# A change to a kernel

A Trainium2 kernel in raw Bass for eight cores. Each change is traced through the code before it is run; then its result is given, and at the end why.

## The inputs

From the reference program:

~~~python
kernel_name = 'mk_sandwich_d1_jaxref_4096_1839da'
def setup_inputs(seed: int = 0):
    np.random.seed(seed)
    _w = jnp.asarray
    def _L0_attn_setup():
        import math
        import jax, jax.numpy as jnp
        import numpy as np
        NUM_HEADS = 32
        HIDDEN = 4096
        HEAD_DIM = HIDDEN // NUM_HEADS
        NEG_INF = -1e+30
        def _alibi_slopes(n: int) -> jnp.ndarray:
            cp2 = 2 ** math.floor(math.log2(n))
            base = 2.0 ** (-2.0 ** (-(math.log2(cp2) - 3)))
            slopes = base ** np.arange(1, cp2 + 1, dtype=np.float64)
            if cp2 != n:
                extra_base = 2.0 ** (-2.0 ** (-(math.log2(2 * cp2) - 3)))
                rem = min(cp2, n - cp2)
                extra = extra_base ** np.arange(1, 1 + 2 * rem, 2, dtype=np.float64)
                slopes = np.concatenate([slopes, extra])
            return jnp.asarray(slopes, dtype=jnp.float32)
        key = jax.random.key(seed)
        k1, k2, k3 = jax.random.split(key, 3)
        B, S = (2, 2048)
        hidden_states = jax.random.normal(k1, (B, S, HIDDEN), dtype=jnp.float32)
        Wqkv = jax.random.normal(k2, (HIDDEN, NUM_HEADS * HEAD_DIM + 2 * HEAD_DIM), dtype=jnp.float32) * 0.02
        Wo = jax.random.normal(k3, (HIDDEN, HIDDEN), dtype=jnp.float32) * 0.02
        return {'hidden_states': hidden_states, 'Wqkv': Wqkv, 'Wo': Wo}
    _L0_attn_in = _L0_attn_setup()
    def _L0_ffn_setup():
        import jax, jax.numpy as jnp
        import numpy as np
        import math
        D = 4096
        TOKENS = (4, 2048)
        P = 0.8
        def conn_dense(kernel, x):
            w = jnp.where(kernel, jnp.asarray(1.0, x.dtype), jnp.asarray(-1.0, x.dtype))
            return x @ w
        def ei_dense(x, kernel, scale, p):
            in_dim = x.shape[-1]
            ne = round(in_dim * p)
            x_exc = x[..., :ne]
            x_inh = x[..., ne:]
            xx = jnp.concatenate([x_exc, -p / (1.0 - p) * x_inh], axis=-1)
            return scale * conn_dense(kernel, xx)
        key = jax.random.key(seed)
        ks = jax.random.split(key, 4)
        x = jax.random.normal(ks[0], (*TOKENS, D), dtype=jnp.float32)
        k0 = jax.random.bernoulli(ks[1], 0.5, (D, D))
        k1 = jax.random.bernoulli(ks[2], 0.5, (D, D))
        k2 = jax.random.bernoulli(ks[3], 0.5, (D, D))
        s = jnp.asarray(1.0 / math.sqrt(D), dtype=jnp.float32)
        return {'x': x, 'k0': k0, 's0': s, 'k1': k1, 's1': s, 'k2': k2, 's2': s}
    _L0_ffn_in = _L0_ffn_setup()
    _d = {
        "L0_attn_hidden_states": _L0_attn_in["hidden_states"],
        "L0_attn_Wqkv": _L0_attn_in["Wqkv"],
        "L0_attn_Wo": _L0_attn_in["Wo"],
        "L0_ffn_k0": _L0_ffn_in["k0"],
        "L0_ffn_s0": _L0_ffn_in["s0"],
        "L0_ffn_k1": _L0_ffn_in["k1"],
        "L0_ffn_s1": _L0_ffn_in["s1"],
        "L0_ffn_k2": _L0_ffn_in["k2"],
        "L0_ffn_s2": _L0_ffn_in["s2"],
    }
    _x0 = _d["L0_attn_hidden_states"]
    _d["L0_attn_hidden_states"] = jax.random.normal(jax.random.fold_in(jax.random.key(seed), 1), (8, 2048, 4096), dtype=_x0.dtype)
    del _x0
    return _d
~~~

## The kernel

This version passes the check below. Parts that the changes do not touch are left out, as marked.

~~~python
import math
import contextlib
import numpy as np
import ml_dtypes
import concourse.bass as bass
import concourse.mybir as mybir
from concourse.bass_utils import run_bass_kernel_spmd
F32 = mybir.dt.float32
BF16 = mybir.dt.bfloat16
U8 = mybir.dt.uint8
U32 = mybir.dt.uint32
F8 = mybir.dt.float8e4
AF = mybir.ActivationFunctionType
ALU = mybir.AluOpType
D = 4096
S = 2048
# ... lines 17 to 19 left out
TB = 512
# ... lines 21 to 30 left out
ROT = (0, 1, 7)
G3 = ((0, 1), (2, 3), (4, 5))
KIB = 512
# ... lines 34 to 48 stand in the diff
    return [float(np.float32(base ** (h + 1))) for h in range(NH)]
SLOPES = _slopes()
def _tier(h):
# ... lines 52 to 58 left out
def _subtiles(h, qq, kt):
    qs = max(0, kt * 128 - qq * 512)
# ... lines 61 to 83 left out
ORDER = [("qkv", 0), ("wo", 0),
         ("qkv", 1), ("f1", 0), ("f2", 0), ("f3", 0), ("wo", 1),
         ("qkv", 2), ("f1", 1), ("f2", 1), ("f3", 1), ("wo", 2),
# ... lines 87 to 108 stand in the diff
for _st in ORDER:
    if _st in LN_AT:
        LNI[LN_AT[_st]] = len(LNI)
XUSE = [(0, 0, tl) for tl in range(4)]
for _st in ORDER:
    if _st in LN2_AT:
        XUSE += [(2, LN2_AT[_st], tl) for tl in LN_ORDER[2]]
    if _st in LN_AT:
        _k, _i = LN_AT[_st]
        XUSE += [(_k, _i, tl) for tl in LN_ORDER[_k]]
XUSE += [(2, 3, tl) for tl in range(4)]
XI = {use: n for n, use in enumerate(XUSE)}
N1 = {use: n for n, use in enumerate([x for x in XUSE if x[0] == 1])}
N2 = {use: n for n, use in enumerate([x for x in XUSE if x[0] == 2])}
X_POOL = ([(1, 3, tl) for tl in LN_ORDER[1]]
          + [(2, 2, tl) for tl in range(4)] + [(2, 3, tl) for tl in range(4)])
# ... lines 125 to 131 stand in the diff
_use = {}
for _st in ORDER:
    for _m in range(NPIECES[_st]):
        _key = (1 if _st[0] in ("qkv", "wo") else 0, (BASE[_st] + _m) % NS)
        _use[_key] = _use.get(_key, 0) + 1
# ... lines 137 to 143 left out
for _st in ORDER:
# ... lines 145 to 148 left out
    if _st in LN2_AT:
        RQ["f", LN2_AT[_st]] = len(RQ)
    if _st in LN_AT:
        _k, _i = LN_AT[_st]
# ... lines 153 to 155 left out
def zrow(kind, i, tl):
    return 4 * LNI[kind, i] + LN_ORDER[kind].index(tl)
# ... lines 158 to 161 left out
def y_off(i, tl):
    if i == 0:
        return Y0[tl]
    return h_base(i) + (tl % 2) * HP + (2 + 2 * (tl // 2)) * SLOT
# ... lines 166 to 172 left out
ATT_TAIL = 7
def att_due(i):
    out = {}
# ... lines 176 to 182 stand in the diff
        m = j * 890 // (n + ATT_TAIL)
        out.setdefault((m // per, m % per), []).append(j)
    return out
ATT_BASE = {}
_j = 0
for _i in range(4):
    ATT_BASE[_i] = _j
# ... lines 190 to 196 stand in the diff
        return [6 + 6 * n for n in range(4)], [4 + 6 * n for n in range(4)]
    if stage[0] == "qkv":
        return [7 + 7 * n for n in range(4)], [5 + 7 * n for n in range(4)]
    return [6 + 6 * n for n in range(4)], [4 + 6 * n for n in range(4)]
def build_program():
    nc = bass.Bass("TRN2", target_bir_lowering=False)
    x_h = nc.dram_tensor("x", [S, D], F32, kind="ExternalInput").ap()
    wq_h = nc.dram_tensor("wq", [34, 128, D], F32, kind="ExternalInput").ap()
    wo_h = nc.dram_tensor("wo", [32, 128, D], F32, kind="ExternalInput").ap()
# ... lines 206 to 214 left out
    x1_h = nc.dram_tensor("x1sp", [S, D], F32, kind="Internal").ap()
# ... lines 216 to 221 left out
    def sbt(name, shape, dt):
        return ctx.enter_context(nc.sbuf_tensor(name, shape, dt))
    big = sbt("big", [128, 144 * KIB], BF16)
# ... lines 225 to 227 left out
    xf = sbt("xf", [128, D], F32)
# ... lines 229 to 244 left out
    rsy = sbt("rsy", [128, 4], F32)
# ... lines 246 to 252 left out
    pb = [ctx.enter_context(nc.psum_tensor(f"pb{n}", [128, 512], F32))
# ... lines 254 to 256 left out
    def sem(name):
        return ctx.enter_context(nc.semaphore(name))
# ... lines 259 to 262 left out
    sPc = sem("sPc")
    sEvA = sem("sEvA")
# ... lines 265 to 278 left out
    sRs = sem("sRs")
    sZN = sem("sZN")
    sTr = sem("sTr")
# ... lines 282 to 287 stand in the diff
    sOUT = [[sem("sOUTS0"), sem("sOUTS1")], [sem("sOUTP0"), sem("sOUTP1")]]
    sWB = [sem(f"sWB{n}") for n in range(NS)]
    sRaw = [sem(f"sRaw{n}") for n in range(4)]
# ... lines 291 to 307 left out
    def piece(n):
        return ring[:, (n % NS) * 1024:(n % NS) * 1024 + 1024]
    def piece8(n):
# ... lines 311 to 323 stand in the diff
            :, :, slot * SLOT + c * 128:slot * SLOT + (c + 1) * 128]
    def op_tile(base, slot, hp, c):
        lo = base + hp * HP + slot * SLOT + c * 128
        return big[:, lo:lo + 128]
    def op_half(base, slot, hp):
        lo = base + hp * HP + slot * SLOT
        return big[:, lo:lo + SLOT]
    def ytm(i, tl, lo, hi):
        return big[:, y_off(i, tl) + lo:y_off(i, tl) + hi]
# ... lines 333 to 343 stand in the diff
            slot = (0, 3)[tl // 2] if r < 2 else (1, 2)[tl // 2]
            lo = h_base(i) + (tl % 2) * HP + slot * SLOT + (r % 2) * 1024
# ... lines 346 to 352 stand in the diff
    def raw(u):
        return big[:, RAW[u % 4]:RAW[u % 4] + 4 * KIB].bitcast(U32)
    def code(u):
        return big[:, CODE[u % 4]:CODE[u % 4] + 4 * KIB].bitcast(U32)
# ... lines 357 to 377 left out
        def wait_ge(self, s, v):
            if v > self.seen.get(id(s), 0):
                self.seen[id(s)] = v
                self.e.wait_ge(s, v)
    def w8_unit(u, lo, hi):
# ... lines 383 to 387 left out
                uu // 8, :, (uu % 8) // 2]
        at = (uu % 2) * 1024
# ... lines 390 to 398 stand in the diff
                    ).then_inc(sRaw[u % 4], 16)
    def code_store(e, u):
# ... lines 401 to 418 left out
    def x_load(e, use):
        kind, i, tl = use
        u = XI[use]
        r0 = i * TB + tl * 128
        src = x1_h if kind == 2 else x_h
        for hf in range(2):
# ... lines 425 to 441 stand in the diff
        for hf in range(2):
            if kind == 1:
                e.wait_ge(sX1, 2 * N1[use] + hf + 1)
                e.dma_start(out=x1_h[r0:r0 + 128, hf * 2048:(hf + 1) * 2048],
                            in_=xf[:, hf * 2048:(hf + 1) * 2048]
                            ).then_inc(sX1S[x_queue(use)][hf], 16)
            if kind == 2:
                e.wait_ge(sO2, 2 * N2[use] + hf + 1)
                e.dma_start(out=out_h[r0:r0 + 128, hf * 2048:(hf + 1) * 2048],
                            in_=row(use)[:, hf * 2048:(hf + 1) * 2048]
                            ).then_inc(sOUT[x_queue(use)][hf], 16)
    with ctx:
        with nc.Block() as blk:
            @blk.sync
            def _(sy):
                for dst, src in ((idt[:], id_h), (onr[:], onr_h),
                                 (tri[:], tri_h), (cs[:], cs_h), (eb[:], eb_h),
                                 (sv1[:], sv_h)):
                    sy.dma_start(out=dst, in_=src).then_inc(sCon, 16)
            @blk.tensor
            def _(t):
# ... lines 463 to 466 left out
            def _(v):
# ... lines 468 to 476 left out
        with nc.Block() as blk:
            @blk.gpsimd
            def _(gp):
                gw = Once(gp)
                def ring_load(stage):
                    kind, i = stage
                    for m in range(NPIECES[stage]):
                        n = BASE[stage] + m
                        p, q = m // 4, m % 4
                        if kind == "qkv":
                            src = (wqb_h if i else wq_h)[QKV_ORDER[p]]
                        else:
# ... lines 489 to 496 stand in the diff
                                gp.wait_ge(sWB[n % NS], 16 * back_count(n - NS))
                        gp.dma_start(out=piece(n), in_=src[:, q * 1024:(q + 1) * 1024]
                                     ).then_inc(sW[1][n % NS], 16)
                def copy(c):
                    gp.dma_start(out=wob_h[c], in_=wo_h[c]).then_inc(sCpO[c // 8], 16)
                ring_load(("qkv", 0))
                ring_load(("wo", 0))
                written_back(gp, BACK)
# ... lines 505 to 512 stand in the diff
                ring_load(("qkv", 3))
                ring_load(("wo", 3))
                for use in X_POOL[:8]:
                    x_load(gp, use)
                    x_store(gp, use)
                for use in X_POOL[8:]:
                    if use == (2, 3, 3):
                        gw.wait_ge(sPc, BASE["f3", 3])
# ... lines 521 to 523 left out
                for hf in range(2):
                    gp.wait_ge(sOUT[0][hf], 16 * 8)
                    gp.wait_ge(sOUT[1][hf], 16 * 8)
            @blk.sync
            def _(sy):
                sw = Once(sy)
                def ring_load(stage):
                    kind, i = stage
                    layer = FFN.index(kind)
                    for m in range(112):
                        n = BASE[stage] + m
                        sw.wait_ge(sPc, n - NS + 1)
# ... lines 536 to 541 left out
                def write_back(stage, p):
                    dst = wqb_h[QKV_ORDER[p]]
                    for q in range(4):
                        n = BASE[stage] + 4 * p + q
                        sy.wait_ge(sW[1][n % NS], 16 * LAND[n][1])
                        sy.dma_start(out=dst[:, q * 1024:(q + 1) * 1024],
                                     in_=piece(n)).then_inc(sWB[n % NS], 16)
                for tl in range(4):
                    for hf in range(2):
                        sy.dma_start(
                            out=row((0, 0, tl))[:, hf * 2048:(hf + 1) * 2048],
# ... lines 553 to 569 stand in the diff
                    made_store(sy, u)
                    if u + 2 < N_UNITS:
                        code_store(sy, u + 2)
                    if u == N_UNITS - 12:
                        x_load(sy, (2, 0, 0))
# ... lines 575 to 590 left out
            def _(t):
                tw = Once(t)
                free = {}
                def bank(b):
                    if b in free:
                        tw.wait_ge(*free[b])
                    return pb[b]
                def landed(n):
                    tw.wait_ge(sW[LAND[n][0]][n % NS], 16 * LAND[n][1])
                def pv(i, j):
                    h, kt = att_steps(i)[j]
                    qs, wd, _ = _subtiles(h, i, kt)
                    g = ATT_BASE[i] + j
                    hh = i * NH + h
                    tw.wait_ge(sEXP, g + 1)
# ... lines 606 to 621 left out
                def back(i, h):
                    hh = i * NH + h
                    tw.wait_ge(sATe, 2 * hh + 2)
# ... lines 625 to 629 left out
                def att(i, j):
                    steps = att_steps(i)
                    n = len(steps)
                    if 2 <= j < n + 2:
                        pv(i, j - 2)
                    if 5 <= j < n + 5 and steps[j - 5][1] == 4 * i + 3:
                        back(i, steps[j - 5][0])
                    if j >= n:
                        return
# ... lines 639 to 649 stand in the diff
                    L = zrow(kind, i, tl)
                    tw.wait_ge(sZN, L + 1)
                    src = zn(kind, i, tl)
                    for r in quarters:
# ... lines 654 to 659 left out
                        m.then_inc(sTr, 1)
                        free[b] = (sTev, 4 * L + r + 1)
                def beside(stage, p, r):
                    if stage in LN_AT:
                        kind, i = LN_AT[stage]
# ... lines 665 to 674 stand in the diff
                                landed(BASE[stage] + 4 * p + q)
                            for tl in range(4):
                                for c in range(32):
# ... lines 678 to 708 stand in the diff
                        for g in range(4):
                            p = 4 * s + g
                            if s == 0:
                                tw.wait_ge(sATv, i * NH + 8 * (g + 1))
                            for tl in range(4):
                                b = (4 * s + tl) % 6
                                if g == 0:
                                    bank(b)
                                for ii in range(8):
                                    c = g * 8 + ii
                                    n = BASE[stage] + 4 * p + ii // 2
                                    if ii % 2 == 0:
# ... lines 721 to 727 stand in the diff
                                        m.then_inc(sPc, 1)
                                if g == 3:
                                    free[b] = (sEvA, EVAB[stage] + 4 * s + tl + 1)
                                beside(stage, p, tl)
                def ready(stage, k, c, q0):
                    if q0 is None:
                        return
                    if k == 0 and c == 0:
                        tw.wait_ge(sOp, 3 * (q0 + 12) + 3)
                    if k == 0 and c > 12:
                        tw.wait_ge(sOp, 3 * (q0 + c) + 1)
                    if k == 1 and c == 14:
                        tw.wait_ge(sOp, 3 * (q0 + 14) + 3)
                    if k == 1 and c == 15:
                        tw.wait_ge(sOp, 3 * (q0 + 15) + 2)
                    if k == 2 and c == 15:
                        tw.wait_ge(sOp, 3 * (q0 + 15) + 3)
                def hidden(stage, src, q0, due, ai, off):
                    for p in range(16):
                        q = QB[stage] + p
                        a, b, g = (ROT[(q + x) % 3] for x in range(3))
                        for k in range(7):
# ... lines 750 to 753 left out
                            elif k == 3:
                                tw.wait_ge(sM2, q + 1)
                            else:
                                tw.wait_ge(sVd, 6 * q + (1, 2, 3)[k - 4])
                            landed(n)
                            for c in range(16):
# ... lines 760 to 767 left out
                                if c == 15:
                                    m.then_inc(sPc, 1)
# ... lines 770 to 774 left out
                def plain_ready(layer, c):
                    if c < 16:
                        tw.wait_ge(sE0, 16 * layer + c + 1)
# ... lines 778 to 834 left out
                def last(i, src, q0):
                    stage = ("f3", i)
                    for j in range(4):
                        jj = JB[stage] + j
                        grp = [G3[(jj + x) % 3] for x in range(3)]
                        for k in range(7):
# ... lines 841 to 844 left out
                            for q4 in range(4):
# ... lines 846 to 863 left out
                                m.then_inc(sPc, 1)
# ... lines 865 to 870 left out
                due, ai = {}, None
                for stage in ORDER:
                    kind, i = stage
                    if kind == "qkv":
                        tw.wait_ge(sTev, 16 * (LNI[0, i] + 1))
# ... lines 876 to 879 left out
                    elif stage == ("f1", 0):
                        tw.wait_ge(sTev, 4 * (zrow(1, 0, 3) + 1))
# ... lines 882 to 886 left out
                    elif kind == "f1":
                        tw.wait_ge(sSum, 2 * i)
                        ai = ATT_AT.get(stage)
                        due = att_due(ai) if ai else {}
# ... lines 891 to 898 left out
            def _(v):
                vw = Once(v)
                def codes(u):
                    vw.wait_ge(sRaw[u % 4], 16 * (u // 4 + 1))
                    if u == 0:
                        vw.wait_ge(sTr, 4 * (zrow(1, 0, 3) + 1))
                    if u >= 4:
                        vw.wait_ge(sUsed, u - 3)
                        vw.wait_ge(sCSt[u % 4], 16 * (u // 4))
# ... lines 908 to 910 left out
                def unit_sums(u):
                    r = raw(u)
# ... lines 913 to 919 stand in the diff
                                    r4[:, 0:1, :].broadcast_to([128, 3, 256]),
                                    ALU.bitwise_xor)
# ... lines 922 to 950 left out
                def plain_out(tile):
                    layer, p = tile // 32, tile % 32 // 2
                    vw.wait_ge(sUsed, 2 * (tile // 2) + 2)
# ... lines 954 to 962 left out
                def plain_stats(j, b):
                    vw.wait_ge(sY0, 8 * j + b + 1)
# ... lines 965 to 975 left out
                def normalise(use):
                    kind, i, tl = use
                    L = zrow(*use)
                    vw.wait_ge(sRs, RQ["x", kind, i, tl] + 1)
                    if L > 1:
                        vw.wait_ge(sTr, 4 * (L - 1))
                    v.tensor_scalar(zn(kind, i, tl), row(use), mvx[:, L % 2, 0:1],
# ... lines 983 to 990 stand in the diff
                def ln0(i):
                    for tl in LN_ORDER[0]:
                        use = (0, i, tl)
                        landed_row(use)
                        row_stats(use)
                        yield
                        normalise(use)
                        yield
# ... lines 999 to 1006 left out
                def ln1(i):
                    vw.wait_ge(sRs, RQ["y", i] + 1)
                    v.scalar_tensor_tensor(c1[:, i, :], mvy[:, :, 0], -1.0,
                                           rsy[:, :], ALU.mult, ALU.mult)
                    for n, tl in enumerate(LN_ORDER[1]):
                        use = (1, i, tl)
# ... lines 1013 to 1021 stand in the diff
                        row_stats(use)
                        yield
                        normalise(use)
                        yield
                        if n == 2 and i > 0:
                            vw.wait_ge(sTev, 4 * (zrow(1, i, 2) + 1))
                            sums(i, 0)
                            yield
                    if i > 0:
                        vw.wait_ge(sTev, 4 * (zrow(1, i, 3) + 1))
                        sums(i, 1)
                        yield
                def ln2(i):
                    vw.wait_ge(sRs, RQ["f", i] + 1)
# ... lines 1036 to 1044 left out
                    for tl in range(4):
                        use = (2, i, tl)
                        for hf in range(2):
                            if i == 3:
                                vw.wait_ge(sEnd[tl], 32)
                            else:
                                vw.wait_ge(sXL[x_queue(use)][hf], 16 * x_count(use))
                            lo, hi = hf * 2048, (hf + 1) * 2048
                            part = row(use)[:, lo:hi]
# ... lines 1054 to 1065 left out
                def att_side(i, j):
                    steps = att_steps(i)
                    n = len(steps)
                    if j < n:
                        h, kt = steps[j]
                        g = ATT_BASE[i] + j
                        if kt >= 4 * i:
                            vw.wait_ge(sST, g + 1)
# ... lines 1074 to 1076 left out
                    if 2 <= j < n + 2 and steps[j - 2][1] in (4 * i + 1, 4 * i + 3):
# ... lines 1078 to 1080 left out
                        vw.wait_ge(sPV, ATT_BASE[i] + j - 1)
                        if hh >= 2:
                            vw.wait_ge(sAT, hh - 1)
                        v.reciprocal(rec[:, 2 * z:2 * z + 2], pb[PV0 + z][:, 128::256])
                        v.drain()
                        for x in range(2):
                            m = v.tensor_scalar(
                                AN[:, hh % 2, 2 * z + x, :],
                                pb[PV0 + z][:, 256 * x:256 * x + 128],
                                rec[:, 2 * z + x:2 * z + x + 1], None, ALU.mult)
                        m.then_inc(sATe, 1)
                    if 6 <= j < n + 6 and steps[j - 6][1] == 4 * i + 3:
# ... lines 1093 to 1099 stand in the diff
                    layer = FFN.index(stage[0])
                    a, b, g = (ROT[(q + x) % 3] for x in range(3))
                    s2, s8 = svec[:, 4 + layer:5 + layer], svec[:, 7 + layer:8 + layer]
# ... lines 1103 to 1107 left out
                    vw.wait_ge(sPc, BASE[stage] + 7 * p + k + 1)
                    if k == 1:
                        vw.wait_ge(sM2, q + 1)
                        v.tensor_tensor(e, half(b), e, ALU.add).then_inc(sVd, 1)
                    if k == 2:
                        vw.wait_ge(sVd, 6 * q + 1)
# ... lines 1114 to 1118 left out
                    if k == 4:
                        vw.wait_ge(sVd, 6 * q + 3)
# ... lines 1121 to 1147 left out
                def last(i, j, k):
# ... lines 1149 to 1152 left out
                    lo, hi = j * 512, j * 512 + 512
                    if k == 0:
                        return
                    vw.wait_ge(sPc, BASE[stage] + 28 * j + 4 * k + 4)
                    for r in range(2):
                        ps = pb[bks[r]][:, :]
                        e, e2, f = (t512(n, r) for n in range(3))
                        if k == 1:
                            vw.wait_ge(sM23, 2 * jj + r + 1)
                            v.tensor_tensor(e, ps, e, ALU.add).then_inc(sV3, 1)
                        if k == 2:
                            vw.wait_ge(sV3, 12 * jj + r + 1)
                            v.tensor_tensor(e2, ps, e, ALU.subtract).then_inc(sV3, 1)
# ... lines 1166 to 1169 left out
                        if k == 4:
                            vw.wait_ge(sV3, 12 * jj + 2 + r + 1)
                            v.tensor_tensor(e2, ps, e2, ALU.add)
                            v.tensor_copy(y3tm(i, 2 + r, lo, hi), ps).then_inc(sV3, 1)
                        if k == 5:
                            vw.wait_ge(sV3, 12 * jj + 4 + r + 1)
                            v.tensor_tensor(y3tm(i, r, lo, hi), ps, f, ALU.add
                                            ).then_inc(sV3, 1)
                        if k == 6:
                            vw.wait_ge(sV3, 12 * jj + 6 + r + 1)
                            v.tensor_tensor(y3tm(i, 2 + r, 2048 + lo, 2048 + hi),
                                            ps, e2, ALU.add).then_inc(sV3, 1)
# ... lines 1182 to 1188 left out
                def slice_stats(stage, s):
                    for tl in range(4):
                        vw.wait_ge(sEvA, EVAB[stage] + 4 * s + tl + 1)
# ... lines 1192 to 1199 left out
                for _ in ln0(0):
                    pass
                due, ai = {}, None
                work = unit_work()
# ... lines 1204 to 1209 stand in the diff
                        for _ in ln1(0):
                            pass
                        codes(0)
                        codes(1)
                    elif kind in ("f1", "f2") and i == 0:
                        due = att_due(1)
                        for t in range(32):
                            tile = t if kind == "f1" else 32 + t
# ... lines 1218 to 1238 left out
                    elif kind in ("f1", "f2"):
                        if kind == "f1":
                            ai = ATT_AT.get(stage)
                            due = att_due(ai) if ai else {}
# ... lines 1243 to 1284 left out
            def _(s):
                sw = Once(s)
# ... lines 1287 to 1301 left out
                def t_evac(kind, i, tl):
                    L = zrow(kind, i, tl)
                    for r in range(4):
                        sw.wait_ge(sTr, 4 * L + r + 1)
                        s.activation(
                            t_dst(kind, i, tl, r).rearrange("p (c n) -> p c n", n=128),
                            pt[T0 + r % 2][:, :, :], AF.Identity).then_inc(sTev, 1)
# ... lines 1309 to 1314 left out
                def beside(stage, p):
                    if stage in LN_AT:
                        kind, i = LN_AT[stage]
                        for n, tl in enumerate(LN_ORDER[kind]):
                            if t_slots(stage)[1][n] == p:
                                rstd_row(kind, i, tl)
                def exps(i, j):
                    h, kt = att_steps(i)[j]
                    qs, wd, subs = _subtiles(h, i, kt)
                    g = ATT_BASE[i] + j
                    sw.wait_ge(sST, g + 1)
                    if kt >= 4 * i:
                        sw.wait_ge(sMSK, diag_count(i) + 4 * h + kt - 4 * i + 1)
                    if g >= 4:
                        sw.wait_ge(sPV, g - 3)
                    for off, w, delta in subs:
                        col = EB_COLS[h, delta]
                        m = s.activation(PT[:, g % 4, off:off + w],
                                         pb[S0 + g % 2][:, off:off + w],
                                         AF.Exp, bias=eb[:, col:col + 1], scale=SCALE)
                    m.then_inc(sEXP, 1)
                def plain_out(tile):
                    layer, p = tile // 32, tile % 32 // 2
                    sw.wait_ge(sHalf, tile // 2 + 1)
# ... lines 1339 to 1343 left out
                    t_evac(0, 0, tl)
                due, ai = {}, None
                for stage in ORDER:
# ... lines 1347 to 1357 stand in the diff
                                m = s.activation(KT[:, i * TB:(i + 1) * TB],
                                                 ps[:, :], AF.Identity)
                            elif p == 1:
                                m = s.activation(
                                    Vb[:, 4 * i:4 * i + 4, 0:128],
# ... lines 1363 to 1369 stand in the diff
                            beside(stage, p)
                        if i == 0:
                            for j in range(120, 128):
                                exps(0, j)
                    elif kind in ("f1", "f2") and i == 0:
                        due = att_due(1)
                        for t in range(32):
                            tile = t if kind == "f1" else 32 + t
# ... lines 1378 to 1383 left out
                    elif kind == "f3" and i == 0:
                        for j in range(4):
                            for b in range(8):
                                if b < 7:
                                    sw.wait_ge(sL0, 7 * j + b + 1)
                                else:
                                    sw.wait_ge(sUsed, 64 + 8 * j + 8)
                                o, tl = b // 4, b % 4
                                lo = (4 * o + j) * 512
                                s.activation(y3tm(0, tl, lo, lo + 512), pb[b][:, :],
                                             AF.Identity).then_inc(sY0, 1)
                        all_stored(s)
                    elif kind in ("f1", "f2"):
                        if kind == "f1":
                            ai = ATT_AT.get(stage)
                            due = att_due(ai) if ai else {}
# ... lines 1400 to 1402 left out
                        for m in range(112):
# ... lines 1404 to 1407 left out
                            if m % 7 == 0:
                                q = QB[stage] + m // 7
                                sw.wait_ge(sPc, BASE[stage] + m + 1)
# ... lines 1411 to 1442 left out
                for tl in range(4):
                    for hf in range(2):
                        part = row((2, 3, tl))[:, hf * 2048:(hf + 1) * 2048]
# ... lines 1446 to 1474 left out
def kernel(L0_attn_hidden_states, L0_attn_Wqkv, L0_attn_Wo,
# ... lines 1476 to 1478 left out
    wo = _by_slices(np.asarray(L0_attn_Wo, dtype=np.float32))
# ... lines 1480 to 1494 left out
~~~

## The check

Each version is built for the chip and then run in the instruction-level simulator with its race detector on. The run must end, and the outputs must be finite and agree with the reference within bounds. A version can fail by a data race, a semaphore race, a deadlock, NaN or inf, wrong values, a read of memory that it has not written, or a refusal by the build. The simulator fills memory that was never written with NaN and refuses most reads of bytes that still belong to an earlier tile.

## Change 1, to the kernel above

~~~diff
--- before.py
+++ after.py
@@ -34,15 +34,20 @@
 GA, GB, QO = 0, 56 * KIB, 112 * KIB
 XN = 56 * KIB
 G0 = 80 * KIB
-Y0 = (40 * KIB, 48 * KIB, 88 * KIB, 96 * KIB)
-RAW = (32 * KIB, 36 * KIB, 71 * KIB, 75 * KIB)
-CODE = tuple((40 + 4 * n) * KIB for n in range(4))
-MADE = tuple((56 + 5 * n) * KIB for n in range(3))
+Y0 = (48 * KIB, 56 * KIB, 64 * KIB, 72 * KIB)
+RAW = (48 * KIB, 52 * KIB, 64 * KIB, 68 * KIB)
+CODE = (56 * KIB, 60 * KIB, 72 * KIB, 76 * KIB)
+MADE = (32 * KIB, 37 * KIB, 42 * KIB)
+XN_AT = (48 * KIB, 80 * KIB, XN, XN)
+Q_AT = (0, QO, QO, QO)
+ALONE = 10
 HP = 28 * KIB
 SLOT = 4 * KIB
 SLOT_OF = (0, 2, 4, 1, 3, 6, 5)
 ZNO = (GA, GA + 28 * KIB)
-ROW_AT = (None, QO, QO + 16 * KIB, GA + 8 * KIB)
+ROW_AT = (None, QO, QO + 16 * KIB, GA + 16 * KIB)
+ROW_B = 32 * KIB
+ZN01 = (32 * KIB, 40 * KIB)
 END_AT = (None, QO, QO + 16 * KIB, GA + 32 * KIB)
 def _slopes():
     base = 2.0 ** (-2.0 ** (-(math.log2(32) - 3)))
@@ -87,22 +92,23 @@
          ("qkv", 3), ("f1", 2), ("f2", 2), ("wo", 3), ("f3", 2),
          ("f1", 3), ("f2", 3), ("f3", 3)]
 FFN = ("f1", "f2", "f3")
-LN_AT = {("wo", 0): (0, 1), ("qkv", 1): (1, 0), ("wo", 1): (0, 2),
+LN_AT = {("qkv", 0): (0, 1), ("qkv", 1): (1, 0), ("wo", 1): (0, 2),
          ("qkv", 2): (1, 1), ("wo", 2): (0, 3), ("qkv", 3): (1, 2),
          ("f3", 2): (1, 3)}
 LN2_AT = {("wo", 1): 0, ("wo", 2): 1, ("f1", 3): 2}
 ATT_AT = {("f1", 0): 1, ("f1", 1): 2, ("f1", 2): 3}
 QKV_ORDER = [32, 33] + list(range(32))
-NTILES = {"qkv": 34, "wo": 32}
-NPIECES = {(_k, _i): {"qkv": 136, "wo": 128}.get(_k, 112 if _i else 0)
-           for _k, _i in ORDER}
+TILES = {("qkv", 0): 34, ("qkv", 1): ALONE, ("qkv", 2): 34, ("qkv", 3): 34}
+NPIECES = {(_k, _i): {"qkv": 4 * TILES.get((_k, _i), 0), "wo": 128}.get(
+    _k, 112 if _i else 0) for _k, _i in ORDER}
 LN_ORDER = {0: (0, 1, 2, 3), 1: (0, 2, 1, 3), 2: (0, 1, 2, 3)}
 BASE, EVAB, QB, JB = {}, {}, {}, {}
 _n = _ea = _q = _j3 = 0
 for _st in ORDER:
     BASE[_st], EVAB[_st], QB[_st], JB[_st] = _n, _ea, _q, _j3
     _n += NPIECES[_st]
-    _ea += NTILES.get(_st[0], 0)
+    _ea += {"wo": 32, "qkv": TILES.get(_st, 0)}.get(_st[0], 0)
+    _ea += 34 - ALONE if _st == ("qkv", 0) else 0
     _q += 16 if _st[0] in ("f1", "f2") and _st[1] else 0
     _j3 += 4 if _st[0] == "f3" and _st[1] else 0
 LNI = {(0, 0): 0}
@@ -125,7 +131,7 @@
 def x_queue(use):
     return 1 if use in X_POOL else 0
 def x_count(use, kind=None):
-    same = [x for x in XUSE[4:] if x_queue(x) == x_queue(use)
+    same = [x for x in XUSE[12:] if x_queue(x) == x_queue(use)
             and kind in (None, x[0])]
     return same.index(use) + 1
 LAND = {}
@@ -176,7 +182,13 @@
     n = len(att_steps(i))
     if i == 0:
         for j in range(n - 8):
-            out.setdefault((4 + j // 4, 2 * (j % 4) + 1), []).append(j)
+            if j < 48:
+                p, e = 7 + j // 6, (2, 5, 7, 10, 12, 15)[j % 6]
+            else:
+                p, e = 15 + (j - 48) // 4, 4 * (j % 4) + 3
+            if p < ALONE:
+                e = e // 2
+            out.setdefault((p, e), []).append(j)
         return out
     per = 14 if i == 1 else 4
     for j in range(n + ATT_TAIL):
@@ -190,7 +202,17 @@
     _j += len(att_steps(_i))
 def diag_count(i):
     return sum(NH * 4 for _ in range(i))
+def q_done(i, p):
+    if i == 0 and p >= ALONE:
+        return EVAB["qkv", 0] + 2 * p - ALONE + 1
+    if i == 1 and p >= ALONE:
+        return EVAB["qkv", 0] + 2 * p - ALONE + 2
+    return EVAB["qkv", i] + p + 1
 def t_slots(stage):
+    if stage == ("qkv", 0):
+        return [3, 4, 5, 6], [2, 3, 4, 5]
+    if stage == ("qkv", 1):
+        return [3, 5, 7, 9], [1, 3, 5, 7]
     if stage[0] == "wo":
         if stage in LN2_AT:
             return [15 + 5 * n for n in range(4)], [13 + 5 * n for n in range(4)]
@@ -282,6 +304,9 @@
     sTev = sem("sTev")
     sXL = [[sem("sXLS0"), sem("sXLS1")], [sem("sXLP0"), sem("sXLP1")]]
     sRow = [sem(f"sRow{n}") for n in range(4)]
+    sRowL = [sem("sRowL0"), sem("sRowL1")]
+    sRowS = [sem("sRowS0"), sem("sRowS1")]
+    sQ0 = sem("sQ0")
     sX1 = sem("sX1")
     sX1S = [[sem("sX1SS0"), sem("sX1SS1")], [sem("sX1SP0"), sem("sX1SP1")]]
     sO2 = sem("sO2")
@@ -311,13 +336,13 @@
         return ring8[:, (n % NS) * 2048:(n % NS) * 2048 + 2048]
     def pieceu(n):
         return ringu[:, (n % NS) * 2048:(n % NS) * 2048 + 2048]
-    def qf(h):
-        return big[:, QO + h * TB:QO + (h + 1) * TB]
-    def xn_moving(c):
-        return big[:, XN:XN + 4 * D].rearrange("p (t f) -> p t f", t=4)[
+    def qf(i, h):
+        return big[:, Q_AT[i] + h * TB:Q_AT[i] + (h + 1) * TB]
+    def xn_moving(i, c):
+        return big[:, XN_AT[i]:XN_AT[i] + 4 * D].rearrange("p (t f) -> p t f", t=4)[
             :, :, c * 128:(c + 1) * 128]
-    def xn_tile(tl, c):
-        lo = XN + tl * D + c * 128
+    def xn_tile(i, tl, c):
+        lo = XN_AT[i] + tl * D + c * 128
         return big[:, lo:lo + 128]
     def op_moving(base, slot, c):
         return big[:, base:base + 2 * HP].rearrange("p (h x) -> p h x", h=2)[
@@ -333,11 +358,11 @@
     def y3tm(i, tl, lo, hi):
         return big[:, y3_off(i, tl) + lo:y3_off(i, tl) + hi]
     def zn(kind, i, tl):
-        lo = ZNO[tl % 2] if kind == 0 else y_off(i, tl)
+        lo = (ZN01 if i < 2 else ZNO)[tl % 2] if kind == 0 else y_off(i, tl)
         return big[:, lo:lo + D]
     def t_dst(kind, i, tl, r):
         if kind == 0:
-            lo = XN + tl * D + r * 1024
+            lo = XN_AT[i] + tl * D + r * 1024
         elif i == 0:
             lo = tl * D + r * 1024
         else:
@@ -346,7 +371,9 @@
         return big[:, lo:lo + 1024]
     def row(use):
         kind, i, tl = use
-        if (kind, i) in ((0, 0), (2, 3)) and tl:
+        if (kind, i) == (1, 0) and LN_ORDER[1].index(tl) % 2:
+            return big[:, ROW_B:ROW_B + 2 * D].bitcast(F32)
+        if (kind, i) in ((0, 0), (0, 1), (2, 3)) and tl:
             lo = (ROW_AT if kind == 0 else END_AT)[tl]
             return big[:, lo:lo + 2 * D].bitcast(F32)
         return xf[:, :]
@@ -390,9 +417,9 @@
         return rows[lo:hi, :, at:at + 1024].rearrange("k p f -> p k f")
     def raw_load(e, u):
         if u == 0:
-            e.wait_ge(sTr, 4 * (zrow(0, 1, 3) + 1))
+            e.wait_ge(sTr, 4 * (zrow(1, 0, LN_ORDER[1][0]) + 1))
         if u == 2:
-            e.wait_ge(sPc, BASE["f1", 0])
+            e.wait_ge(sTr, 4 * (zrow(1, 0, LN_ORDER[1][1]) + 1))
         if u >= 4:
             e.wait_ge(sMade, u - 3)
         e.dma_start(out=raw(u).bitcast(U8), in_=k_h[u // 32][u % 32]
@@ -425,17 +452,39 @@
             before = XUSE[u - 1]
             if before[0] < 2:
                 e.wait_ge(sZN, zrow(*before) + 1)
-            if before[0] == 1:
+            if before == (1, 0, LN_ORDER[1][3]):
+                e.wait_ge(sRowS[0], 64)
+                e.wait_ge(sRowS[1], 64)
+            elif before[0] == 1:
                 e.wait_ge(sX1S[x_queue(before)][hf], 16 * x_count(before, 1))
             if before[0] == 2 and before[1] < 3:
                 e.wait_ge(sOUT[x_queue(before)][hf], 16 * x_count(before, 2))
-            if kind == 2:
+            if kind == 2 and i > 0:
                 spill = (1, i, tl)
                 e.wait_ge(sX1S[x_queue(spill)][hf], 16 * x_count(spill, 1))
             e.dma_start(out=row(use)[:, hf * 2048:(hf + 1) * 2048],
                         in_=src[r0:r0 + 128, hf * 2048:(hf + 1) * 2048]
                         ).then_inc(sEnd[tl] if (kind, i) == (2, 3)
                                    else sXL[x_queue(use)][hf], 16)
+    def x1_load(e, n):
+        tl = LN_ORDER[1][n]
+        if n == 0:
+            e.wait_ge(sZN, zrow(0, 1, 0) + 1)
+        if n == 1:
+            e.wait_ge(sTr, 4 * (zrow(0, 1, 3) + 1))
+        if n > 1:
+            e.wait_ge(sRowS[n % 2], 32)
+        for hf in range(2):
+            e.dma_start(out=row((1, 0, tl))[:, hf * 2048:(hf + 1) * 2048],
+                        in_=x_h[tl * 128:tl * 128 + 128, hf * 2048:(hf + 1) * 2048]
+                        ).then_inc(sRowL[n % 2], 16)
+    def x1_store(e, n):
+        tl = LN_ORDER[1][n]
+        for hf in range(2):
+            e.wait_ge(sX1, 2 * N1[1, 0, tl] + hf + 1)
+            e.dma_start(out=x1_h[tl * 128:tl * 128 + 128, hf * 2048:(hf + 1) * 2048],
+                        in_=row((1, 0, tl))[:, hf * 2048:(hf + 1) * 2048]
+                        ).then_inc(sRowS[n % 2], 16)
     def x_store(e, use):
         kind, i, tl = use
         r0 = i * TB + tl * 128
@@ -489,8 +538,8 @@
                             src = (wob_h if i else wo_h)[p]
                             if i:
                                 gw.wait_ge(sCpO[p // 8], 16 * 8)
-                        if stage == ("qkv", 1) and m % 16 == 15:
-                            copy(m // 16)
+                        if stage == ("qkv", 0) and m >= 72 and m % 16 == 8:
+                            copy((m - 72) // 16)
                         if n >= NS:
                             gw.wait_ge(sPc, n - NS + 1)
                             if n - NS < BACK:
@@ -505,8 +554,8 @@
                 ring_load(("qkv", 1))
                 for u in range(N_UNITS):
                     raw_load(gp, u)
-                    if u >= 4 and u % 3 == 1 and u < 76:
-                        copy(8 + (u - 4) // 3)
+                    if u >= 4 and u % 3 == 1 and u < 88:
+                        copy(4 + (u - 4) // 3)
                 ring_load(("wo", 1))
                 ring_load(("qkv", 2))
                 ring_load(("wo", 2))
@@ -553,17 +602,23 @@
                             in_=x_h[tl * 128:tl * 128 + 128,
                                     hf * 2048:(hf + 1) * 2048]
                             ).then_inc(sRow[tl], 16)
+                for tl in range(4):
+                    sy.wait_ge(sZN, zrow(0, 0, tl) + 1)
+                    for hf in range(2):
+                        sy.dma_start(
+                            out=row((0, 1, tl))[:, hf * 2048:(hf + 1) * 2048],
+                            in_=x_h[TB + tl * 128:TB + tl * 128 + 128,
+                                    hf * 2048:(hf + 1) * 2048]
+                            ).then_inc(sRow[tl], 16)
                 for p in range(34):
                     write_back(("qkv", 0), p)
-                    if p == 5:
-                        x_load(sy, (0, 1, 0))
-                for tl in range(1, 4):
-                    x_load(sy, (0, 1, tl))
-                x_load(sy, (1, 0, LN_ORDER[1][0]))
-                for n, tl in enumerate(LN_ORDER[1]):
-                    x_store(sy, (1, 0, tl))
-                    if n < 3:
-                        x_load(sy, (1, 0, LN_ORDER[1][n + 1]))
+                    if p == 20:
+                        x1_load(sy, 0)
+                        x1_load(sy, 1)
+                for n in range(4):
+                    x1_store(sy, n)
+                    if n < 2:
+                        x1_load(sy, n + 2)
                 code_store(sy, 0)
                 code_store(sy, 1)
                 for u in range(N_UNITS):
@@ -639,11 +694,11 @@
                     h, kt = steps[j]
                     qs, wd, _ = _subtiles(h, i, kt)
                     g = ATT_BASE[i] + j
-                    tw.wait_ge(sEvA, EVAB["qkv", i] + 2 + h + 1)
+                    tw.wait_ge(sEvA, q_done(i, h + 2))
                     bank(S0 + g % 2)
                     t.matmul(pb[S0 + g % 2][:, 0:wd],
                              KT[:, kt * 128:(kt + 1) * 128],
-                             qf(h)[:, qs:TB],
+                             qf(i, h)[:, qs:TB],
                              start=True, stop=True).then_inc(sST, 1)
                     free[S0 + g % 2] = (sEXP, g + 1)
                 def transposes(kind, i, tl, quarters=range(4)):
@@ -665,10 +720,30 @@
                         for n, slot in enumerate(t_slots(stage)[0]):
                             if slot == p:
                                 transposes(kind, i, LN_ORDER[kind][n], (r,))
+                def q_tile(stage, p, i, b, due, e0):
+                    out = pb[b][:, :].rearrange("p (t n) -> p t n", t=4)
+                    for c in range(32):
+                        n = BASE[stage] + 4 * p + c // 8
+                        if c % 8 == 0:
+                            landed(n)
+                        m = t.matmul(out,
+                                     piece(n)[:, (c % 8) * 128:(c % 8 + 1) * 128],
+                                     xn_moving(i, c),
+                                     start=(c == 0), stop=(c == 31))
+                        if stage == ("qkv", 0) and p >= ALONE and i == 0:
+                            if c == 31:
+                                m.then_inc(sQ0, 1)
+                        elif c % 8 == 7:
+                            m.then_inc(sPc, 1)
+                        if c % 4 == 3:
+                            for j in due.get((p, e0 + c // 4), []):
+                                att(0, j)
+                        if c % 8 == 7:
+                            beside(stage, p, c // 8)
                 def qkv(i, due):
                     stage = ("qkv", i)
-                    for p in range(34):
-                        b = p % 2
+                    for p in range(TILES[stage]):
+                        b = 0 if i == 0 and p >= ALONE else p % 2
                         bank(b)
                         if p == 1:
                             for q in range(4):
@@ -678,31 +753,20 @@
                                     n = BASE[stage] + 4 * p + c // 8
                                     m = t.matmul(
                                         pb[b][:, tl * 128:(tl + 1) * 128],
-                                        xn_tile(tl, c),
+                                        xn_tile(i, tl, c),
                                         piece(n)[:, (c % 8) * 128:(c % 8 + 1) * 128],
                                         start=(c == 0), stop=(c == 31))
                                     if tl == 3 and c % 8 == 7:
                                         m.then_inc(sPc, 1)
                         else:
-                            out = pb[b][:, :].rearrange("p (t n) -> p t n", t=4)
-                            for c in range(32):
-                                n = BASE[stage] + 4 * p + c // 8
-                                if c % 8 == 0:
-                                    landed(n)
-                                m = t.matmul(out,
-                                             piece(n)[:, (c % 8) * 128:(c % 8 + 1) * 128],
-                                             xn_moving(c),
-                                             start=(c == 0), stop=(c == 31))
-                                if c % 8 == 7:
-                                    m.then_inc(sPc, 1)
-                                if c % 4 == 3 and c < 31:
-                                    for j in due.get((p, c // 4), []):
-                                        att(0, j)
-                                if c % 8 == 7:
-                                    beside(stage, p, c // 8)
-                        for j in due.get((p, 7), []):
-                            att(0, j)
-                        free[b] = (sEvA, EVAB[stage] + p + 1)
+                            q_tile(stage, p, i, b, due, 0)
+                        free[b] = (sEvA, q_done(i, p))
+                        if i == 0 and p >= ALONE:
+                            if p == ALONE:
+                                tw.wait_ge(sTev, 4 * (zrow(0, 1, 3) + 1))
+                            bank(1)
+                            q_tile(stage, p, 1, 1, due, 8)
+                            free[1] = (sEvA, q_done(1, p))
                 def wo(i):
                     stage = ("wo", i)
                     for s in range(8):
@@ -721,7 +785,7 @@
                                         landed(n)
                                     m = t.matmul(
                                         pb[b][:, :],
-                                        qf(c)[:, tl * 128:tl * 128 + 128],
+                                        qf(i, c)[:, tl * 128:tl * 128 + 128],
                                         piece(n)[:, (ii % 2) * 512:(ii % 2 + 1) * 512],
                                         start=(c == 0), stop=(c == 31))
                                     if tl == 3 and ii % 2 == 1:
@@ -913,7 +977,7 @@
                     r4 = r.rearrange("p (n f) -> p n f", n=4)
                     o5 = made(u).rearrange("p (n f) -> p n f", n=5)
                     if u == 0:
-                        vw.wait_ge(sPc, BASE["f1", 0])
+                        vw.wait_ge(sRowS[1], 64)
                     if u >= 3:
                         vw.wait_ge(sMSt[u % 3], 16 * (u // 3))
                     v.tensor_tensor(o5[:, 0:5:2, :], r4[:, 1:4, :],
@@ -983,8 +1047,11 @@
                                     rsx[:, L % 2:L % 2 + 1],
                                     ALU.subtract, ALU.mult).then_inc(sZN, 1)
                 def landed_row(use):
-                    if XI[use] < 4:
-                        vw.wait_ge(sRow[use[2]], 32)
+                    if use[0] == 0 and use[1] < 2:
+                        vw.wait_ge(sRow[use[2]], 32 * use[1] + 32)
+                    elif use[:2] == (1, 0):
+                        n = LN_ORDER[1].index(use[2])
+                        vw.wait_ge(sRowL[n % 2], 32 * (n // 2) + 32)
                     else:
                         for hf in range(2):
                             vw.wait_ge(sXL[x_queue(use)][hf], 16 * x_count(use))
@@ -1013,9 +1080,10 @@
                         landed_row(use)
                         for hf in range(2):
                             lo, hi = hf * 2048, (hf + 1) * 2048
+                            part = row(use)[:, lo:hi]
                             v.scalar_tensor_tensor(
-                                xf[:, lo:hi], ytm(i, tl, lo, hi),
-                                rsy[:, tl:tl + 1], xf[:, lo:hi],
+                                part, ytm(i, tl, lo, hi),
+                                rsy[:, tl:tl + 1], part,
                                 ALU.mult, ALU.add).then_inc(sX1, 1)
                         v.drain()
                         yield
@@ -1093,7 +1161,7 @@
                         h = steps[j - 6][0]
                         vw.wait_ge(sAT, i * NH + h + 1)
                         v.tensor_copy(
-                            qf(h).rearrange("p (t n) -> p t n", t=4),
+                            qf(i, h).rearrange("p (t n) -> p t n", t=4),
                             pt[AT0][:, 0:4, :]).then_inc(sATv, 1)
                 def hidden(stage, dst, p, k):
                     q = QB[stage] + p
@@ -1204,6 +1272,8 @@
                 for stage in ORDER:
                     kind, i = stage
                     if kind == "qkv" and i == 0:
+                        for _ in ln0(1):
+                            pass
                         for j in range(128 + ATT_TAIL):
                             att_side(0, j)
                     elif kind == "qkv" and i == 1:
@@ -1347,11 +1417,22 @@
                     kind, i = stage
                     if kind == "qkv":
                         due = att_due(0) if i == 0 else {}
-                        for p in range(34):
+                        for p in range(TILES[stage]):
                             for e in range(8):
                                 for j in due.get((p, e), []):
                                     exps(0, j)
                             turned(stage, p)
+                            if i == 0 and p >= ALONE:
+                                sw.wait_ge(sQ0, p - ALONE + 1)
+                                s.activation(qf(0, p - 2), pb[0][:, :], AF.Identity
+                                             ).then_inc(sEvA, 1)
+                                for e in range(8, 16):
+                                    for j in due.get((p, e), []):
+                                        exps(0, j)
+                                sw.wait_ge(sPc, BASE[stage] + 4 * p + 4)
+                                s.activation(qf(1, p - 2), pb[1][:, :], AF.Identity
+                                             ).then_inc(sEvA, 1)
+                                continue
                             sw.wait_ge(sPc, BASE[stage] + 4 * p + 4)
                             ps = pb[p % 2]
                             if p == 0:
@@ -1363,7 +1444,7 @@
                                     ps[:, :].rearrange("p (a b) -> p a b", b=128),
                                     AF.Identity)
                             else:
-                                m = s.activation(qf(p - 2), ps[:, :], AF.Identity)
+                                m = s.activation(qf(i, p - 2), ps[:, :], AF.Identity)
                             m.then_inc(sEvA, 1)
                             if p == 0 and i > 0:
                                 rstd(("y", i - 1), mvy[:, :, 1], rsy[:, :])
~~~

### Trace

1. The hunks in order.
 - Constants: Y0, RAW, CODE, MADE move; XN_AT, Q_AT, ALONE, ROW_B, ZN01 are new; ROW_AT[3] moves (all but `ALONE` regions of `big`).
 - ORDER tables: layer norm (0,1) moves from ("wo",0) to ("qkv",0); ("qkv",1) shrinks to 10 tiles; EVAB gets 24 extra evacuations.
 - x_count starts at XUSE[12:]; att_due(0) is re-spread; q_done and two t_slots cases are new.
 - Semaphores sRowL, sRowS and sQ0 are new.
 - qf, xn_moving, xn_tile, zn, t_dst and row take the block index; row sends odd-numbered (1,0) rows to ROW_B.
 - raw_load waits change; x_load waits change; x1_load and x1_store are new; `copy` moves; the sync queue is rewritten.
 - Tensor: q_tile and paired tiles on banks 0 and 1. Vector: landed_row, ln1 on row(use), ln0(1) in qkv 0, made wait. Scalar: paired evacuations.

2. Layout in KiB per partition. In qkv 0: Q 0..32, ZN01 32..48, XN of block 0 48..80, XN of block 1 80..112, Q of block 1 112..144. Rows (0,1,1..3) lie at 112..128, 128..144 and 16..32. Does qf(0,16), at 16, overwrite row (0,1,3)? It is written at p = 18, and at p = 10 the tensor queue runs `tw.wait_ge(sTev, 4 * (zrow(0, 1, 3) + 1))`, which is after every normalise of block 1. qf(1,8..31) at 120..144 is written only from p = 10, behind the same wait. Both close.

3. Reload of rows (0,1,tl): `sy.wait_ge(sZN, zrow(0, 0, tl) + 1)` precedes the DMA. sZN is incremented by the normalise, the last reader of row (0,0,tl). The landing wait is 32*1+32 = 64, which is four DMAs of 16. This closes.

4. Rows of (0,1) have L = 4..7. Scalar's rstd slots are 2,3,4,5 and the transposes are at 3,4,5,6. Normalise L = 6 reuses ZN01[0] and waits sTr 20, given by row 4 at slot 3; L = 7 waits sTr 24, given at slot 4. No cycle appears among the printed lines. The body of `turned` is left out.

5. Paired tiles. The evacuations number 10 + 2*24 = 58 and EVAB["wo",0] is 34 + 24 = 58. q_done(0,10) = 11, q_done(1,10) = 12, q_done(0,33) = 57. Scalar evacuates block 0 first, then block 1, so these agree. sPc advances only in the second tile of a pair, four times per p, so a ring piece is released after both uses. For bank 0 the next pair waits q_done(0,p), for bank 1 q_done(1,p).

6. Attention due: j = 0 is at p = 7 with e = 2//2 = 1. j = 47 is at p = 14, head 11, tile 13, evacuated in the previous round. j = 48 is at p = 15, head 12, tile 14; j = 119 is at p = 32, head 29, tile 31. Each waits on an evacuation scalar reaches earlier in its own order. Scalar issues e 0..7 before its wait on sQ0, and 8..15 before sPc. No cycle.

7. Copies: m = 72, 88, 104, 120 give c = 0..3; u = 4, 7, ..., 85 gives 28 more, c = 4..31. Each sCpO still reaches 8*16.

8. RAW[0] at 48 lies in Y0[0] and waits for the transposes of (1,0,0). RAW[2] at 64 lies in Y0[2] and waits for those of (1,0,2), second in LN_ORDER[1]. CODE[0] at 56 lies in Y0[1]; codes(0) waits for the row of tl 3, the last. MADE at 32..47 overlaps ROW_B; `vw.wait_ge(sRowS[1], 64)` covers both stores from ROW_B, and vector's own reads are covered by the wait in `codes(0)` for the transposes of (1,0,3), which follow that row's normalise. These close.

9. x1_load, first trips. n = 0 writes xf after sZN of (0,1,0), the last reader of xf. n = 1 writes ROW_B after sTr 4*(zrow(0,1,3)+1), so ZN01 has been transposed. Both close.

10. x1_load for n = 2, tl = 1. LN_ORDER[1] = (0,2,1,3), so index 2 is even and row((1,0,1)) is xf, the buffer of n = 0. Its only wait is `if n > 1: e.wait_ge(sRowS[n % 2], 32)`. sRowS[0] reaches 32 when both halves of x1_store(0) have landed. Does that follow all reads of xf for row (1,0,0)? x1_store waits `sX1, 2 * N1[1, 0, tl] + hf + 1`, incremented by the two scalar_tensor_tensor instructions. After them ln1 runs `v.drain()`, `row_stats(use)` and `normalise(use)`, and normalise reads `row(use)`, here xf. So the store may finish before the normalise has started.

11. Can another chain order that normalise before the load? On sync the sequence is x1_store(0), x1_load(2), x1_store(1), x1_load(3). x1_load(2) sits directly behind x1_store(0), so no later wait helps. Earlier waits on sync concern sZN of (0,0,tl) and of (0,1,0), sTr of (0,1,3), and the write-backs of qkv 0, all before ln1(0), and sX1 of row (1,0,0), raised before its row_stats and normalise. The x_load path has it: `if before[0] < 2: e.wait_ge(sZN, zrow(*before) + 1)`. The new function bypasses it.

12. Timing. normalise waits `sRs, RQ["x", kind, i, tl] + 1`, which scalar gives in `beside` at slot 1 of qkv 1, after tile 1 is evacuated. ln1 begins after the rstd of ("y",0) at p = 0. So the normalise trails the sX1 increments by about a tile of tensor work, and the store and reload run in that window. The Trainium skill's DMA page states that once the full increment has arrived, that DMA's data has landed; it says nothing of a vector read. The load's write of xf and the vector reads of xf are unordered.

13. n = 3 is the same: ROW_B, holding row (1,0,2), is refilled after sRowS[1] = 32, with no wait for the normalise of (1,0,2). The load (2,0,0) does wait sZN of (1,0,3), so only these two trips are exposed.

14. Forecast: the layout, the counts and the paired tiles close where printed. The reload of xf in x1_load(2) has no order against the row_stats and normalise reads of row (1,0,0). The absence of order holds on every schedule, and it would corrupt values as well, but the race detector meets the conflicting accesses before the outputs are compared. A data race is expected.

Verdict before the run: it fails with a data race (chance of passing: 4 in 100).

### Result

The version failed with a data race.

~~~text
RaceCondition: Single-core race (core 0)
WRITE(xf) without proper synchronization with prior op READ(xf) which is DVE instruction #479, but this WRITE is only synchronized with DVE instructions through #478. The current op is SDMA packets on HWDGE queue of SP (qSPDynamicHW) engines 0,1,2,3,4,5,6,7,8,9,10,11,12,13,14,15 (#164 on engine 0).
Prior Instruction I-43829 : DVE BNStats out=[dt.float32@bnx_set:[[48, 128], [1, 6]]] in=[dt.float32@xf_set:[[4096, 128], [1, 512]]] 
Current Instruction I-2792 :  SP DMACopy out=[dt.float32@xf_set:[[4096, 128], [1, 2048]]] in=[dt.float32@x_set+524288:[[4096, 128], [1, 2048]]] queue=qSPDynamicHW mode=Copy oob_is_err=True cce_op=AluOpType.bypass single_packet=False ant_dge_precooked=True  update:S[sRowL0]+=16
~~~

## Trying a fix

Steps 10 to 13 found it. Offset 524288 is 128 rows of 4096, so I-2792 is `x1_load(2)`, updating `sRowL0`; I-43829, #479, is likely the `row_stats` read. The repair adds the bypassed `sZN` wait, which also covers the `ROW_B` reload.

~~~diff
--- before.py
+++ after.py
@@ -475,4 +475,5 @@
         if n > 1:
             e.wait_ge(sRowS[n % 2], 32)
+            e.wait_ge(sZN, zrow(1, 0, LN_ORDER[1][n - 2]) + 1)
         for hf in range(2):
             e.dma_start(out=row((1, 0, tl))[:, hf * 2048:(hf + 1) * 2048],
~~~

The two reloads now wait for `sZN` 9 and 10, each raised by the last vector read of its buffer; the store wait stays. No cycle appears: those normalises need rows 0 and 1 of the order, the rstd slots 1 and 3 and earlier transposes, none of which needs the held reload. The main risk is a second fault in the moved regions of `big`, whose later users stand partly in left-out lines. Chance of passing: 80 in 100.

The patched version passed the check.

The pass confirms that the missing wait was the reported fault and that the forecast's second fault did not show. The patched version was not run on a chip. The patch cures the fault: the store wait stays, and each reload now also follows its buffer's last vector read. It gives up only the overlap of that reload with the row's statistics and normalise. The `ROW_B` half was not tested alone. That `row_stats` issues the BNStats is a guess at its left-out body.

## Why change 1 failed

The rule, from the message and the Trainium skill's overview: engines are ordered only by semaphores, and a store's completion says nothing about another engine's later read of the same buffer. Before the change, `x_load` protected this reload with `e.wait_ge(sZN, zrow(*before) + 1)`, raised by the last vector reader.

A chip has the same missing order: the statistics or the normalise could read the raw data of row (1,0,1) as that of row (1,0,0). Not run.

The trace in hindsight. The forecast was right. Steps 10 and 11 decided it, and both hold. The message shows a statistics read; the normalise read named beside it is not in the message. Step 13's second place stood in the failing version too, and the n - 2 term covers it. Step 4 admitted that `turned` is left out; the body of `row_stats` is also left out, so the BNStats line is the only sight of that read. Step 12's "about a tile of tensor work" is an estimate. The patched version's pass settles the layout and count doubts of steps 2 to 8 for the simulator.

To carry over. When a new load replaces a shared one and refills a row buffer, list every engine that reads the old row, including reads issued after the spill's source was ready, and see that the refill is ordered, directly or through a chain of waits, after each engine's last read; the spill's completion by itself covers only the spill and what came before it.
